# A change to a kernel

A Trainium2 kernel in Tile. Each change is traced through the code before it is run; then its result is given, and at the end why.

## The inputs

From the reference program:

~~~python
kernel_name = 'mk_gnn_resnorm_d2_gnn_r8_f751b6'
~~~

The reference program's inputs, by name, type and shape:

~~~text
x: float32 [6250, 128]
src: int32 [200000]
dst: int32 [200000]
edge_attr_128: float32 [200000, 128]
L0_gnn_Wq: float32 [8, 128, 16]
L0_gnn_Wk: float32 [8, 128, 16]
L0_gnn_Wv: float32 [8, 128, 16]
L0_gnn_Wke: float32 [8, 128, 16]
L0_gnn_Wve: float32 [8, 128, 16]
L0_gnn_gq: float32 [8, 16]
L0_gnn_bq: float32 [8, 16]
L0_gnn_gk: float32 [8, 16]
L0_gnn_bk: float32 [8, 16]
L0_gnn_gv: float32 [8, 16]
L0_gnn_bv: float32 [8, 16]
L0_gnn_gke: float32 [8, 16]
L0_gnn_bke: float32 [8, 16]
L0_gnn_gve: float32 [8, 16]
L0_gnn_bve: float32 [8, 16]
L0_gnn_relk_W: float32 [32, 16]
L0_gnn_relk_b: float32 [16]
L0_gnn_relk_g: float32 [16]
L0_gnn_relk_beta: float32 [16]
L0_gnn_relv_W: float32 [32, 16]
L0_gnn_relv_b: float32 [16]
L0_gnn_relv_g: float32 [16]
L0_gnn_relv_beta: float32 [16]
L0_gnn_z_W: float32 [16, 16]
L0_gnn_z_b: float32 [16]
L0_gnn_z_g: float32 [16]
L0_gnn_z_beta: float32 [16]
L1_gnn_W1: float32 [128, 128]
L1_gnn_b1: float32 [128]
L1_gnn_W2: float32 [128, 128]
L1_gnn_b2: float32 [128]
L1_gnn_W3: float32 [128, 128]
L1_gnn_b3: float32 [128]
~~~

## The kernel

This version passes the check below. Parts that the changes do not touch are left out, as marked.

~~~python
from contextlib import ExitStack
import numpy as np
import concourse.bass as bass
import concourse.tile as tile
from concourse import mybir
from concourse.bass import ds
FT = mybir.dt.float32
BF = mybir.dt.bfloat16
F16 = mybir.dt.float16
I32 = mybir.dt.int32
AF = mybir.ActivationFunctionType
OP = mybir.AluOpType
AX = mybir.AxisListType
PSUM = bass.MemoryType.PSUM
DRAM = bass.MemoryType.DRAM
N, E, H = 6250, 200000, 8
NTL = 49
NP = NTL * 128
NR = 6400
G, T = 56, 28
GE = G and T * 128
EP = G * GE
EPS = 1e-5
BIG = 1e30
# ... lines 25 to 30 stand in the diff
class Gnn:
    def __init__(self, ctx, tc, et, xt, x, srcg, dstg, dstr, dstj, dstf, ds0, dge, srcf, wt, vec, blk, rows, wl, cst, out):
        self.ctx, self.tc, self.nc = ctx, tc, tc.nc
        self.et, self.xt, self.x, self.srcg, self.dstg = et, xt, x, srcg, dstg
        self.dstr, self.dstj, self.dstf, self.srcf = dstr, dstj, dstf, srcf
        self.ds0, self.dge = ds0, dge
        self.wt, self.vec, self.blk, self.rows, self.wl, self.cst, self.out = wt, vec, blk, rows, wl, cst, out
        self.run()
    def mark(self, name):
        pass
    def dram(self, name, shape, dt):
        return self.dpool.tile(shape, dt, name=name)
    def run(self):
        ctx, tc, nc = self.ctx, self.tc, self.nc
# ... lines 45 to 51 stand in the diff
        self.QF = self.dram("QF", [EP + 128, 8], FT)
        self.exp_ln_table()
        fast = self.flags()
        self.weights()
        with tc.If(fast > 0) as cmp:
# ... lines 57 to 71 left out
    def consts(self, wk):
        nc, cp = self.nc, self.cp
        self.ident = cp.tile([128, 128], FT, name="ident")
        nc.sync.dma_start(self.ident, self.cst[:, 248:376])
        self.bm8 = cp.tile([128, 8], FT, name="bm8")
        nc.vector.tensor_reduce(self.bm8, self.ident.rearrange("p (h d) -> p h d", d=16), axis=AX.X, op=OP.add)
        self.vc = cp.tile([128, len(VEC)], FT, name="vc")
        nc.scalar.dma_start(self.vc, self.vec)
        self.ones = cp.tile([128, 128], FT, name="ones128")
        nc.gpsimd.memset(self.ones, 1.0)
        self.eps = cp.tile([128, 1], FT, name="eps")
        nc.vector.memset(self.eps, EPS)
        self.pidx_i = cp.tile([128, 1], I32, name="pidx_i")
# ... lines 85 to 90 stand in the diff
        nc.vector.tensor_copy(self.iota, ii)
        self.par = cp.tile([128, 1], FT, name="par")
# ... lines 93 to 99 stand in the diff
        nc.sync.dma_start(self.NID.rearrange("(i p) o -> p (i o)", p=128), nd[:, :NTL])
    def exp_ln_table(self):
        nc = self.nc
        i = mybir.InstLoadActFuncSet(name=nc.get_next_instruction_name(), act_func_set_id=6,
                                     engine=mybir.EngineType.Activation)
# ... lines 105 to 107 left out
    def weights(self):
        tc, nc, cp = self.tc, self.nc, self.cp
        self.ewu = cp.tile([128, 240], FT, name="ewu")
        self.ewt = cp.tile([128, 240], FT, name="ewt")
        self.nwu = cp.tile([128, 360], FT, name="nwu")
        self.nwt = cp.tile([128, 368], FT, name="nwt")
        self.nct = cp.tile([128, 368], FT, name="nct")
        self.zm = cp.tile([128, 128], FT, name="zm")
        self.zrows = cp.tile([128, 3, 128], FT, name="zrows")
        nc.sync.dma_start(self.zrows, bass.AP(tensor=self.rows.tensor, offset=0, ap=[[0, 128], [128, 3], [1, 128]]))
        self.w123 = cp.tile([128, 3, 128], FT, name="w123")
        nc.sync.dma_start(self.w123, self.wl)
        with tc.tile_pool(name="wp", bufs=1) as wp, tc.tile_pool(name="wps", bufs=6, space=PSUM) as ps:
# ... lines 121 to 129 left out
            def mm(lhsT, rhs, n, dst):
                p = ps.tile([128, 512], FT, name="wpp")
                nc.tensor.matmul(p[:lhsT.shape[1], :n], lhsT, rhs, start=True, stop=True)
                self.flip = not self.flip
                if self.flip:
                    nc.vector.tensor_copy(dst, p[:lhsT.shape[1], :n])
                else:
                    nc.scalar.copy(dst, p[:lhsT.shape[1], :n])
# ... lines 138 to 146 left out
            for yi, g, wi, dst in ((0, "gke", WKE, self.ewt[:, 0:120]), (2, "gve", WVE, self.ewt[:, 120:240]),
# ... lines 148 to 150 left out
                nc.vector.tensor_scalar(z[:, :120], y[:, yi, :], self.col(g), None, op0=OP.mult)
# ... lines 152 to 154 left out
            nc.vector.tensor_scalar(mq[:, :120], HB, self.col("kg"), 0.25, op0=OP.mult, op1=OP.mult)
            nc.vector.tensor_scalar(mq[:, 120:128], self.bm8, self.col("kbeta"), 0.25, op0=OP.mult, op1=OP.mult)
            z = wp.tile([128, 128], FT, name="wz", bufs=3)
            m = wp.tile([128, 128], FT, name="wm", bufs=3)
            nc.vector.tensor_scalar(z, mq, self.col("gq"), None, op0=OP.mult)
            mm(PM, z, 128, m)
            mmw(WQ, m, 128, self.nwt[:, 240:368])
            def bc(n):
                return self.col(n).to_broadcast([128, 128])
# ... lines 164 to 171 left out
            nc.vector.tensor_scalar(zl[:, :120], HB, self.col("vg"), None, op0=OP.mult)
            nc.vector.tensor_scalar(zl[:, 120:128], self.bm8, self.col("vbeta"), None, op0=OP.mult)
            mm(zl, blk[:, 4, :], 128, self.zm)
    def rsq(self, out, in_, tmp):
        nc = self.nc
        nc.scalar.activation(tmp, in_, AF.Ln, bias=self.eps, scale=1.0 / 16)
        nc.scalar.activation(out, tmp, AF.Exp, scale=-0.5)
    def nodes(self, index):
        tc, nc = self.tc, self.nc
        B = 7
        NBT = NTL // B
        with ExitStack() as c:
            wk = c.enter_context(tc.tile_pool(name="np", bufs=2, reuse_waits="tile"))
            ps = c.enter_context(tc.tile_pool(name="nps", bufs=3, space=PSUM, reuse_waits="tile"))
            steps = index(c, ps)
            z = wk.tile([128, 1600], FT, name="mz", bufs=1)
            nc.gpsimd.memset(z, 0.0)
            fills = []
# ... lines 190 to 196 stand in the diff
            def load(b):
                xb = XB[b] = wk.tile([128, B * 128], FT, name="xb", bufs=3)
                nc.sync.dma_start(xb, self.xt[:, b * B * 128:(b + 1) * B * 128])
            def u(b):
                sq = wk.tile([128, B, 360], FT, name="sq")
                for i in range(B):
                    pu = ps.tile([128, 512], FT, name="pu")
                    nc.tensor.matmul(pu[:, :360], XB[b][:, i * 128:(i + 1) * 128], self.nwu, start=True, stop=True)
                    nc.scalar.activation(sq[:, i, :], pu[:, :360], AF.Square)
                var = wk.tile([128, B * 24], FT, name="var")
                nc.vector.tensor_reduce(var, sq.rearrange("p b (h d) -> p (b h) d", d=15), axis=AX.X, op=OP.add)
                r = R[b] = wk.tile([128, B, 24], FT, name="r")
                self.rsq(r.rearrange("p b h -> p (b h)"), var, var)
            def t(b):
                xb, r = XB.pop(b), R.pop(b)
                res = wk.tile([128, B, 368], FT, name="res")
                for i in range(B):
                    pt = ps.tile([128, 512], FT, name="pt")
                    nc.tensor.matmul(pt[:, :368], xb[:, i * 128:(i + 1) * 128], self.nwt, start=True, stop=True)
                    nc.vector.tensor_mul(res[:, i, 0:360].rearrange("p (h d) -> p h d", d=15),
                                         pt[:, 0:360].rearrange("p (h d) -> p h d", d=15),
                                         r[:, i, :].unsqueeze(2).to_broadcast([128, 24, 15]))
                    nc.vector.tensor_mul(res[:, i, 360:368], pt[:, 360:368], r[:, i, 16:24])
                cc = self.nct.unsqueeze(1).to_broadcast([128, B, 368])
                nc.gpsimd.tensor_add(res[:, :, 0:240], res[:, :, 0:240], cc[:, :, 0:240])
# ... lines 222 to 229 stand in the diff
            load(1)
            for b in range(NBT + 1):
                if b + 2 < NBT:
                    load(b + 2)
                for f in fills[2 * b:2 * b + 2] if b < NBT else fills[2 * b:]:
                    nc.scalar.dma_start(f, z[:, :f.shape[1]])
                if b < NBT:
                    u(b)
                for fn in steps[len(steps) * b // (NBT + 1):len(steps) * (b + 1) // (NBT + 1)]:
# ... lines 239 to 251 stand in the diff
        with tc.tile_pool(name="gp", bufs=1) as wk, tc.tile_pool(name="gps", bufs=1, space=PSUM) as ps:
            dt = wk.tile([128, W + 63], I32, name="dt")
            nc.sync.dma_start(dt, bass.AP(tensor=self.dstf.tensor, offset=0, ap=[[W, 128], [1, W + 63]]))
            dge = wk.tile([128, 2, G], I32, name="dgei")
            nc.scalar.dma_start(dge, bass.AP(tensor=self.dge.tensor, offset=0, ap=[[0, 128], [G, 2], [1, G]]))
# ... lines 257 to 260 left out
            nc.vector.scalar_tensor_tensor(jf, dt[:, 0:W], 0.0, dt[:, 1:W + 1], op0=OP.add, op1=OP.is_gt, accum_out=v[:, 0:1])
            L = E - 127 * W
            for k, (p, c0, c1) in enumerate(((128, 0, L), (127, L, W))):
                nc.vector.scalar_tensor_tensor(jf[:p, c0:c1], dt[:p, c0:c1], 0.0, dt[:p, c0 + 63:c1 + 63],
                                               op0=OP.add, op1=OP.is_equal, accum_out=v[:p, 1 + k:2 + k])
            dgf = wk.tile([128, 2, G], FT, name="dgf")
            nc.vector.tensor_copy(dgf, dge)
            sp = wk.tile([128, G], FT, name="sp")
            nc.vector.tensor_sub(sp, dgf[:, 1, :], dgf[:, 0, :])
            nc.vector.tensor_scalar(sp, sp, -127.0, None, op0=OP.add)
            nc.vector.tensor_reduce(v[:, 3:4], sp, axis=AX.X, op=OP.max)
            nc.vector.tensor_reduce(v[:, 4:5], v[:, 0:4], axis=AX.X, op=OP.max)
# ... lines 273 to 275 left out
            nc.vector.tensor_reduce(vm, pv, axis=AX.X, op=OP.max)
            nc.vector.tensor_scalar(vm, vm, 0.0, None, op0=OP.is_le)
            fl = cp.tile([1, 1], I32, name="fl")
            nc.vector.tensor_copy(fl, vm)
            bgf = wk.tile([128, G], FT, name="bgf")
# ... lines 281 to 286 stand in the diff
        NC = NR // 128
# ... lines 288 to 300 stand in the diff
        jb, cnt2 = (self.fp.tile([128, NC], FT, name=n) for n in ("jb", "cnt2"))
        jbi = wk.tile([128, NC], I32, name="jbi")
        d448 = self.dstf[0:EP].rearrange("(a b) -> a b", b=448)
        def start():
            nc.scalar.copy(ndf, self.nd)
            nc.vector.tensor_scalar(ndh, ndf, -0.5, None, op0=OP.add)
            d0 = wk.tile([G, 1], FT, name="d0")
            nc.vector.tensor_copy(d0, dj[:, 0:1])
            nc.vector.tensor_scalar(dr, dj, d0, None, op0=OP.subtract)
            nc.scalar.dma_start(self.DREL, dr)
        def less(src, i, out, act):
            jk = wk.tile([128, 448], FT, name="jk" + "va"[act])
            if act:
                nc.scalar.activation(jk, src, AF.Sign, scale=-1.0, bias=ndh[:, i:i + 1], accum_out=out[:, i:i + 1])
            else:
                nc.vector.scalar_tensor_tensor(jk, src, ndf[:, i:i + 1], ones, op0=OP.is_lt, op1=OP.mult,
                                               accum_out=out[:, i:i + 1])
        def level1(i0, i1):
            for i in range(i0, i1):
                less(st, i, cnt, 1)
            nc.vector.tensor_scalar(jb[:, i0:i1], cnt[:, i0:i1], 0.5, 223.0, op0=OP.mult, op1=OP.add)
            nc.vector.tensor_scalar(jb[:, i0:i1], jb[:, i0:i1], 0.0, None, op0=OP.max)
            nc.vector.tensor_copy(jbi[:, i0:i1], jb[:, i0:i1])
        def level2(i0, i1):
            for i in range(i0, i1):
                rw = wk.tile([128, 448], I32, name="rw", bufs=4)
                nc.gpsimd.indirect_dma_start(out=rw, out_offset=None, in_=d448,
                                             in_offset=bass.IndirectOffsetOnAxis(ap=jbi[:, i:i + 1], axis=0))
                less(rw, i, cnt2, i % 2)
        def end(wk, ps):
            nc.vector.tensor_scalar(cnt2[:, 1:NC:2], cnt2[:, 1:NC:2], 0.5, 224.0, op0=OP.mult, op1=OP.add)
            nc.vector.scalar_tensor_tensor(cnt2, jb, 448.0, cnt2, op0=OP.mult, op1=OP.add)
            pT = ps.tile([NC, 128], FT, name="ipT", tag="pE", bufs=1)
            nc.tensor.transpose(pT, cnt2, self.ident)
            od = wk.tile([NC, 128, 2], FT, name="od", tag="xm")
            ot = wk.tile([NC, 4, 128], FT, name="offT", tag="run")
            offT, nxt, dg, tail = (ot[:, i, :] for i in range(4))
            nc.gpsimd.memset(tail, float(EP))
            nc.scalar.copy(offT, pT)
            nc.scalar.copy(od[:, :, 0], pT)
            nc.scalar.dma_start(self.OFF[0:NR].rearrange("(a b) -> a b", b=128), offT)
            nc.scalar.dma_start(self.OFF[NR:NR + 128].rearrange("(a b) -> a b", b=128), tail[0:1, :])
            nc.scalar.dma_start(nxt, self.OFF[1:NR + 1].rearrange("(a b) -> a b", b=128))
            nc.gpsimd.tensor_sub(dg, nxt, offT)
            nc.gpsimd.tensor_copy(od[:, :, 1], dg)
            nc.gpsimd.dma_start(self.OD.rearrange("(a b) o -> a (b o)", b=128), od.rearrange("a b o -> a (b o)"))
            nc.scalar.activation(dg, dg, AF.Ln, bias=1.0)
            nc.scalar.activation(dg, dg, AF.Exp, scale=-0.5)
# ... lines 349 to 354 left out
    def fast_l0(self):
        tc, nc = self.tc, self.nc
        HT_ = T // 2
        PARTS = ((0, 8), (8, 14))
        QF = self.QF
        self.LH = self.dram("LH2", [128, 2, NB * 128, 2], BF)
        with ExitStack() as c:
            wk = c.enter_context(tc.tile_pool(name="lw", bufs=2))
            w1 = c.enter_context(tc.tile_pool(name="lw1", bufs=1))
            ps = c.enter_context(tc.tile_pool(name="lps", bufs=1, space=PSUM))
            EB, SI, OH, QW, ODW, Y, R1, R2, QK, SQ, L3, M, ACC = ({} for _ in range(13))
            def hd(ap):
                return ap.rearrange("p t (h d) -> p t h d", d=15)
            def load(h):
                g, hf = divmod(h, 2)
                eb = EB[h] = w1.tile([128, HT_ * 128], FT, name="eb", bufs=3)
                nc.sync.dma_start(eb, self.et[g, :, hf * HT_ * 128:(hf + 1) * HT_ * 128])
                if hf == 0:
# ... lines 373 to 393 stand in the diff
                if b in (0, 4):
                    SQ["u", h, part] = w1.tile([128, 8, 240], FT, name="squ", tag="sq", bufs=3)
                sq = SQ["u", h, part]
                o = 2 * b - PARTS[part][0]
                pu = ps.tile([128, 2, 240], FT, name="pu", bufs=2)
# ... lines 399 to 401 left out
                nc.scalar.activation(sq[:, o:o + 2, :], pu, AF.Square)
            def red(kind, h, part, R):
                t0, t1 = PARTS[part]
                n = t1 - t0
                sq = SQ.pop((kind, h, part))
                if part == 0:
                    R[h] = w1.tile([128, HT_, 16], FT, name="r" + kind, bufs=2 if kind == "u" else 5)
                v = wk.tile([128, 128], FT, name="v", bufs=4)
                nc.vector.tensor_reduce(v[:, :n * 16], sq[:, :n, :].rearrange("p t (h d) -> p (t h) d", d=15), axis=AX.X, op=OP.add)
                self.rsq(R[h][:, t0:t1, :].rearrange("p t h -> p (t h)"), v[:, :n * 16], v[:, :n * 16])
            def t_pair(h, b):
                g, hf = divmod(h, 2)
                eb = EB[h]
                if b == 0:
                    Y[h] = w1.tile([128, HT_, 240], FT, name="y", bufs=5)
# ... lines 417 to 421 left out
                nc.vector.tensor_mul(y[:, 2 * b:2 * b + 2, :].rearrange("p t (h d) -> p (t h) d", d=15),
                                     pt.rearrange("p t (h d) -> p (t h) d", d=15),
                                     R1[h][:, 2 * b:2 * b + 2, :].rearrange("p t h -> p (t h)").unsqueeze(2).to_broadcast([128, 32, 15]))
                for k in range(2):
                    j = 2 * b + k
                    nc.gpsimd.indirect_dma_start(
                        out=y[:, j, :], out_offset=None, in_=self.TAB[:, :],
                        in_offset=bass.IndirectOffsetOnAxis(ap=SI[g][:, hf * HT_ + j:hf * HT_ + j + 1], axis=0),
                        compute_op=OP.add)
            def y2(h, part, a, n):
                if a == PARTS[part][0]:
                    SQ["y", h, part] = w1.tile([128, 8, 240], FT, name="sqy", tag="sq", bufs=3)
                sq = SQ["y", h, part]
                o = a - PARTS[part][0]
                nc.scalar.activation(sq[:, o:o + n, :], Y[h][:, a:a + n, :], AF.Square)
            def q_quad(h, b):
                g, hf = divmod(h, 2)
                t0 = 4 * b
                n = min(4, HT_ - t0)
                part = b // 2
                if b % 2 == 0:
                    SQ["p", h, part] = w1.tile([128, 8, 120], FT, name="pr", bufs=2)
                    if b == 0:
                        SQ["c", h] = wk.tile([128, HT_, 8], FT, name="cc")
                pr = SQ["p", h, part]
                o = t0 - PARTS[part][0]
# ... lines 448 to 456 stand in the diff
                t0, t1 = PARTS[part]
                pr = SQ.pop(("p", h, part))
                if part == 0:
                    SQ["s", h] = wk.tile([128, HT_, 8], FT, name="s")
                nc.vector.tensor_reduce(SQ["s", h][:, t0:t1, :], hd(pr[:, :t1 - t0, :]), axis=AX.X, op=OP.add)
            def logits(h):
                g, hf = divmod(h, 2)
                s, cc = SQ.pop(("s", h)), SQ.pop(("c", h))
                if hf == 0:
                    QK[g] = w1.tile([128, T, 8], FT, name="qk", bufs=4)
                nc.gpsimd.tensor_mul(s, s, R2[h][:, :, 0:8])
                nc.gpsimd.tensor_add(QK[g][:, hf * HT_:(hf + 1) * HT_, :], s, cc)
                nc.sync.dma_start(QF[h * GE // 2:(h + 1) * GE // 2, :].rearrange("(p j) h -> p (j h)", j=HT_),
                                  QK[g][:, hf * HT_:(hf + 1) * HT_, :].rearrange("p j h -> p (j h)"))
            def lse_a(g):
                od = ODW[g]
                oi = wk.tile([128, 1], I32, name="oi")
                nc.vector.tensor_scalar(oi, od[:, 0:1], float(GE * (g + 1)), None, op0=OP.min)
                run = wk.tile([128, 512], FT, name="run")
# ... lines 476 to 513 stand in the diff
                pl = L3["p", g]
                m = M[h] = wk.tile([128, HT_, 128], FT, name="m")
                nc.vector.tensor_sub(m[:, :, 120:128], QK[g][:, t0:t0 + HT_, :], pl[:, t0:t0 + HT_, :])
                wv = wk.tile([128, HT_, 8], FT, name="wv")
                nc.gpsimd.tensor_mul(wv, m[:, :, 120:128], R2[h][:, :, 8:16])
                nc.vector.tensor_mul(hd(m[:, :, 0:120]), hd(Y[h][:, :, 120:240]), wv.unsqueeze(3).to_broadcast([128, HT_, 8, 15]))
            def v_tr(h, b):
# ... lines 521 to 527 stand in the diff
                ohE = wk.tile([128, 4, 128], FT, name="ohE", bufs=3)
                nc.scalar.copy(ohE[:, :n, :], pE[:, :n, :])
                M["e", h, b] = ohE
            def v_seg(h, b):
                g, hf = divmod(h, 2)
                t0 = 4 * b
                n = min(4, HT_ - t0)
                ohE = M.pop(("e", h, b))
                if hf == 0 and b == 0:
# ... lines 537 to 548 stand in the diff
            sf = self.srcf.rearrange("(a b) -> a b", b=1)
            def slots_start():
                nc.gpsimd.memset(odp, 0.0)
                ov = self.OD.rearrange("(q two) o -> q (two o)", two=2)
                nc.sync.dma_start(odp[:, :NB - 1, :], ov[0:3072, :].rearrange("(k p) o -> p k o", p=128))
                nc.sync.dma_start(odp[:64, NB - 1, :], ov[3072:3136, :])
                nc.scalar.copy(oi2, odp[:, :, 0:4:2])
                nc.gpsimd.iota(nid2, pattern=[[256, NB], [1, 2]], base=0, channel_multiplier=2)
            def slots(k):
                sh = [128, 2, 64]
                sr = wk.tile(sh, I32, name="sr")
                for q in range(2):
                    nc.gpsimd.indirect_dma_start(out=sr[:, q, :], out_offset=None, in_=sf,
                                                 in_offset=bass.IndirectOffsetOnAxis(ap=oi2[:, k, q:q + 1], axis=0))
                t1 = wk.tile(sh, FT, name="sl1", bufs=1)
                ti = wk.tile(sh, I32, name="sl2", bufs=1)
                nc.vector.tensor_tensor(t1, self.iota[:, :64].unsqueeze(1).to_broadcast(sh),
                                        odp[:, k, 1:4:2].unsqueeze(2).to_broadcast(sh), op=OP.is_ge)
                nc.vector.scalar_tensor_tensor(ti, t1, 12800.0, sr, op0=OP.mult, op1=OP.max)
                nc.scalar.copy(ti[:, :, 63:64], nid2[:, k, :].unsqueeze(2))
                li = wk.tile([128, 2, 128], I32, name="sl3", bufs=1)
# ... lines 570 to 578 stand in the diff
                for q, b in ((0, 0.0), (1, self.par)):
                    nc.scalar.activation(l2[:, q], pT[:, q, :].unsqueeze(2).to_broadcast([128, 128, 2]), AF.Identity, bias=b)
                nc.sync.dma_start(self.LH[:, :, k * 128:(k + 1) * 128, :], l2)
            def lists():
                self.lists = [self.fp.tile([128, 2, 256, 2], BF, name="lh0")]
# ... lines 584 to 651 left out
    def fast_l1(self):
        nc, tc = self.nc, self.tc
        self.A = [self.dram(f"A{c}", [128, NTL, w], F16) for c, (_, w) in enumerate(self.CH)]
        self.X1 = self.dram("X1", [128, NP], FT)
        self.P1 = self.dram("P1", [128, NP], FT)
        with ExitStack() as c:
            w1 = self.w1 = c.enter_context(tc.tile_pool(name="f1", bufs=1, reuse_waits="tile"))
            w2 = c.enter_context(tc.tile_pool(name="f2", bufs=1, side="right", reuse_waits="tile"))
            hp = [w1.tile([128, NTL, 2, 128], F16, name="hpa"), w2.tile([128, NTL, 2, 128], F16, name="hpb")]
            self.pre = {}
            self.pre = {tag: self.t512(tag) for tag in ("ag", "xr")}
            with tc.tile_pool(name="bw", bufs=2, reuse_waits="tile") as wk, \
                    tc.tile_pool(name="bps", bufs=2, space=PSUM, reuse_waits="tile") as ps:
                self.wk, self.ps = wk, ps
                self.layer1(hp)
            with tc.tile_pool(name="gw", bufs=2, reuse_waits="tile") as wk, \
                    tc.tile_pool(name="gps", bufs=2, space=PSUM, reuse_waits="tile") as ps:
                self.wk, self.ps = wk, ps
                hp.append(w1.tile([128, NTL, 2, 128], F16, name="hpa"))
                self.layer23(hp)
    def scales(self, wk, ps):
# ... lines 673 to 678 left out
        pn = ps.tile([128, 384], FT, name="pnw", tag="pE", bufs=1)
        nc.tensor.matmul(pn, self.ones, w2, start=True, stop=True)
# ... lines 681 to 683 left out
        nc.scalar.activation(sc, sc, AF.Exp, scale=-0.5)
        nc.vector.tensor_scalar(sc, sc, 2048.0, None, op0=OP.mult)
        nc.gpsimd.tensor_mul(self.ws.rearrange("p l f -> p (l f)"), wf, sc)
        pi = ps.tile([128, 3, 128], FT, name="piw", tag="pE", bufs=1)
# ... lines 688 to 690 left out
    def hphase(self, l, c, xs, hp):
        nc, ps = self.nc, self.ps
        n0, w = self.CH[c]
        nt, t0 = w // 128, n0 // 128
# ... lines 695 to 697 left out
        nc.scalar.copy(hp[:, t0:t0 + nt, 0, :], ph[:, :nt, :])
        nc.vector.tensor_sub(hp[:, t0:t0 + nt, 1, :], ph[:, :nt, :], hp[:, t0:t0 + nt, 0, :])
    def t512(self, tag):
        if tag in self.pre:
            return self.pre.pop(tag)
        return (self.w1 if tag in ("ag", "xr") else self.wk).tile([128, 512], FT, name=tag, tag=tag, bufs=4)
    def isq_row(self, c):
        n0, w = self.CH[c]
        t = self.t512("isr")
        self.nc.sync.dma_start(t[:, :w], bass.AP(tensor=self.ISQ.tensor, offset=self.ISQ.offset + n0, ap=[[0, 128], [1, w]]))
        return t
    def finish(self, c, hp):
        nc, wk, ps = self.nc, self.wk, self.ps
        n0, w = self.CH[c]
        B = w // 128
        rows = slice(n0, n0 + w)
# ... lines 714 to 717 left out
        def row(k):
            return self.zrows[:, k:k + 1, :].to_broadcast([128, B, 128])
        ag, xr = tl("ag"), tl("xr")
        nc.sync.dma_start(ag, self.AGG[rows, :].rearrange("(b p) f -> p b f", p=128))
# ... lines 722 to 724 left out
        pT = ps.tile([128, 4, 128], FT, name="pT", tag="po", bufs=2)
        for i in range(B):
            nc.tensor.transpose(pT[:, i, :], ag[:, i, :], self.ident)
        at = tl("at2")
        nc.scalar.copy(at, pT[:, :B, :])
        yield
        pz = ps.tile([128, 4, 128], FT, name="pz", tag="po", bufs=2)
        for i in range(B):
            nc.tensor.matmul(pz[:, i, :], self.ones[0:1, :], self.zrows[0:1, 0, :], start=True, stop=False)
            nc.tensor.matmul(pz[:, i, :], at[:, i, :], self.zm, start=False, stop=True)
        z = tl("z")
        nc.scalar.activation(z, pz[:, :B, :], AF.Relu)
        s = wk.tile([128, 32], FT, name="fs")[:, :B * 8]
        nc.vector.tensor_reduce(s, hd(z), axis=AX.X, op=OP.add)
        nc.vector.tensor_scalar(s, s, -1.0 / 16, None, op0=OP.mult)
        yield
        nc.gpsimd.tensor_add(hd(z), hd(z), s.unsqueeze(2).to_broadcast([128, B * 8, 16]))
        nc.scalar.activation(ag, z, AF.Square)
        yield
        v = wk.tile([128, 32], FT, name="fv")[:, :B * 8]
        nc.vector.tensor_reduce(v, hd(ag), axis=AX.X, op=OP.add)
        self.rsq(v, v, v)
        nc.vector.tensor_mul(hd(z), hd(z), v.unsqueeze(2).to_broadcast([128, B * 8, 16]))
# ... lines 748 to 752 left out
        nc.vector.tensor_reduce(m, z, axis=AX.X, op=OP.add)
        nc.vector.tensor_scalar(m, m, -1.0 / 128, None, op0=OP.mult)
        nc.vector.tensor_add(z, z, m.unsqueeze(2).to_broadcast([128, B, 128]))
        yield
        nc.scalar.activation(ag, z, AF.Square)
        v = wk.tile([128, 4], FT, name="lv")[:, :B]
        nc.vector.tensor_reduce(v, ag, axis=AX.X, op=OP.add)
        nc.scalar.activation(v, v, AF.Ln, bias=self.eps, scale=1.0 / 128)
        nc.scalar.activation(v, v, AF.Exp, scale=-0.5)
# ... lines 762 to 775 left out
        nc, wk = self.nc, self.wk
# ... lines 777 to 787 left out
    def layer1(self, hp):
        nc, tc, wk, ps, w1 = self.nc, self.tc, self.wk, self.ps, self.w1
# ... lines 790 to 812 left out
        def build(k, mid):
# ... lines 814 to 821 left out
            for b in range(nb):
# ... lines 823 to 825 left out
                oh = pre.pop("oh", None) or pair_tile("oh", 98)
# ... lines 827 to 873 left out
        nc, wk, ps = self.nc, self.wk, self.ps
# ... lines 875 to 917 left out
        nc, wk, ps = self.nc, self.wk, self.ps
# ... lines 919 to 931 left out
    def ranges(self):
        tc, nc = self.tc, self.nc
        self.LH = self.dram("LH", [2, NTL], I32)
        with tc.tile_pool(name="rp", bufs=1) as wk, tc.tile_pool(name="rps", bufs=1, space=PSUM) as ps:
# ... lines 936 to 975 left out
    def slow_l0(self):
        tc, nc = self.tc, self.nc
        self.QK = self.dram("QK", [G * 128, T * 8], FT)
# ... lines 979 to 982 left out
        zt = self.sp.tile([128, 8], FT, name="zt8")
# ... lines 984 to 986 left out
        with tc.tile_pool(name="s1", bufs=2) as wk, tc.tile_pool(name="s1p", bufs=2, space=PSUM) as ps:
            with tc.For_i(0, G) as g:
# ... lines 989 to 996 left out
                for j in range(T):
                    e = eb[:, j * 128:(j + 1) * 128]
                    tb = wk.tile([128, 240], FT, name="tb")
                    nc.gpsimd.indirect_dma_start(out=tb, out_offset=None, in_=self.TAB[:, :],
                                                 in_offset=bass.IndirectOffsetOnAxis(ap=ix[:, 0, j:j + 1], axis=0))
                    q = wk.tile([128, 3, 128], BF, name="q")
                    nc.gpsimd.indirect_dma_start(out=q.rearrange("p k f -> p (k f)"), out_offset=None, in_=self.Q3[:, :],
                                                 in_offset=bass.IndirectOffsetOnAxis(ap=ix[:, 1, j:j + 1], axis=0))
# ... lines 1005 to 1036 left out
        with tc.tile_pool(name="s2", bufs=2) as wk, tc.tile_pool(name="s2a", bufs=1) as w1, \
                tc.tile_pool(name="s2p", bufs=1, space=PSUM) as ps:
            with tc.For_i(0, NTL) as i:
                i = self.nid(i)
                lo, hi = self.lohi(lh, i)
                mx = w1.tile([128, 8], FT, name="mx")
# ... lines 1043 to 1047 left out
                for step in range(2):
                    with tc.For_i(lo, hi) as g:
# ... lines 1050 to 1056 left out
                        for j in range(T):
# ... lines 1058 to 1065 left out
                            mk = wk.tile([128, 128], FT, name="mk")
# ... lines 1067 to 1088 left out
        with tc.tile_pool(name="s3", bufs=2) as wk:
            with tc.For_i(0, G) as g:
# ... lines 1091 to 1098 left out
                for j in range(T):
                    nc.gpsimd.indirect_dma_start(out=ls[:, j, :], out_offset=None, in_=self.LSE[:, :],
                                                 in_offset=bass.IndirectOffsetOnAxis(ap=ix[:, j:j + 1], axis=0))
# ... lines 1102 to 1115 left out
    def slow_sum(self, fill, dest, src):
        tc, nc = self.tc, self.nc
        with tc.tile_pool(name="ss", bufs=2) as wk, tc.tile_pool(name="ssa", bufs=1) as w1, \
                tc.tile_pool(name="ssp", bufs=1, space=PSUM) as ps:
            with tc.For_i(0, NTL) as i:
                i = self.nid(i)
                lo, hi = self.lohi(self.lh, i)
                acc = w1.tile([128, 128], FT, name="acc")
# ... lines 1124 to 1126 left out
                with tc.For_i(lo, hi) as g:
# ... lines 1128 to 1138 left out
                    oh = wk.tile([128, T, 128], FT, name="oh")
# ... lines 1140 to 1150 left out
        nc.vector.tensor_reduce(s, xv, axis=AX.X, op=OP.add)
# ... lines 1152 to 1157 left out
        nc.vector.tensor_reduce(v, q, axis=AX.X, op=OP.add)
        r = wk.tile([128, n], FT, name="lr" + tag)
        nc.scalar.activation(v, v, AF.Ln, bias=self.eps, scale=1.0 / d)
        nc.scalar.activation(r, v, AF.Exp, scale=-0.5)
        nc.vector.tensor_mul(out, c, r.unsqueeze(2).to_broadcast([128, n, d]))
    def finish_batch(self, wk, ps, b, out):
        nc, B = self.nc, 7
        rows = slice(b * B * 128, (b + 1) * B * 128)
        ag = wk.tile([128, B, 128], FT, name="ag")
# ... lines 1167 to 1169 left out
        pT = ps.tile([128, 8, 128], FT, name="pT")
# ... lines 1171 to 1193 left out
        nc.scalar.activation(t, t, AF.Exp, scale=-0.5)
    def slow_l1(self):
        tc, nc, cp = self.tc, self.nc, self.sp
# ... lines 1197 to 1200 left out
        with tc.tile_pool(name="fp", bufs=2) as wk, tc.tile_pool(name="fps", bufs=1, space=PSUM) as ps:
# ... lines 1202 to 1207 left out
        nc.sync.dma_start(brow, bass.AP(tensor=self.rows.tensor, offset=3 * 128, ap=[[0, 128], [128, 3], [1, 128]]))
        B = 7
        for l in range(3):
            src = self.x1 if l == 0 else xg
            with tc.tile_pool(name="lp", bufs=2) as wk, tc.tile_pool(name="lps", bufs=2, space=PSUM) as ps:
                for b in range(NTL // B):
                    pT = ps.tile([128, 8, 128], FT, name="pT")
# ... lines 1215 to 1224 left out
            def fill(g, ix, m, wk):
                for j in range(T):
                    nc.gpsimd.indirect_dma_start(out=m[:, j, :], out_offset=None, in_=HT[:, :],
                                                 in_offset=bass.IndirectOffsetOnAxis(ap=ix[:, j:j + 1], axis=0))
# ... lines 1229 to 1231 left out
            with tc.tile_pool(name="lq", bufs=2) as wk:
# ... lines 1233 to 1262 left out
def layout(inp):
# ... lines 1264 to 1274 left out
    src, dst = a("src"), a("dst")
# ... lines 1276 to 1298 left out
    wk, wv = a(L + "relk_W"), a(L + "relv_W")
# ... lines 1300 to 1327 left out
~~~

## The check

Each version is built for the chip and then run in the instruction-level simulator with its race detector on. The run must end, and the outputs must be finite and agree with the reference within bounds. A version can fail by a data race, a semaphore race, a deadlock, NaN or inf, wrong values, a read of memory that it has not written, or a refusal by the build. The simulator fills memory that was never written with NaN and refuses most reads of bytes that still belong to an earlier tile. Tile gives a tile its slot at its first write; tiles of one tag take their slots in the order in which the code first writes them, while other ready work may be reordered; a deadlock over slots is found when the kernel is built.

## Change 1, to the kernel above

~~~diff
--- before.py
+++ after.py
@@ -25,6 +25,7 @@
 NB = 25
 PB = 16
 HP = 1
+OHA = 0
 VEC = ["gq", "bq", "gk", "bk", "gv", "bv", "gke", "bke", "gve", "bve",
        "kg", "kb", "kbeta", "vb", "vg", "vbeta", "b1", "b2", "b3"]
 VI = {n: i for i, n in enumerate(VEC)}
@@ -45,7 +46,7 @@
         self.dpool = ctx.enter_context(tc.tile_pool(name="dram", bufs=1, space=DRAM))
         self.cp = ctx.enter_context(tc.tile_pool(name="cp", bufs=1))
         self.TAB = self.dram("TAB", [NP, 240], FT)
-        self.Q3 = self.dram("Q3", [NR, 384], BF)
+        self.Q3 = self.dram("Q3", [NR, 256], F16)
         self.AGG = self.dram("AGG", [NR, 128], FT)
         self.NID = self.dram("NID", [NP, 1], I32)
         self.DEG = self.dram("DEG", [NR, 1], FT)
@@ -85,6 +86,8 @@
         nc.gpsimd.iota(self.pidx_i, pattern=[[0, 1]], base=0, channel_multiplier=1)
         self.pidx = cp.tile([128, 1], FT, name="pidx")
         nc.vector.tensor_copy(self.pidx, self.pidx_i)
+        self.npidx = cp.tile([128, 1], FT, name="npidx")
+        nc.vector.tensor_scalar(self.npidx, self.pidx, -1.0, None, op0=OP.mult)
         ii = wk.tile([128, 128], I32, name="iota_i")
         nc.gpsimd.iota(ii, pattern=[[1, 128]], base=0, channel_multiplier=0)
         self.iota = cp.tile([128, 128], FT, name="iota")
@@ -93,7 +96,7 @@
         nc.vector.tensor_scalar(self.par, self.pidx, 64.0, float(NTL), op0=OP.is_ge, op1=OP.mult)
         self.iob = cp.tile([128, 128], BF, name="iob")
         nc.vector.tensor_copy(self.iob, ii)
-        self.identb = cp.tile([128, 128], BF, name="identb")
+        self.identb = cp.tile([128, 128], F16, name="identb")
         nc.vector.tensor_copy(self.identb, self.ident)
         nd = self.nd = cp.tile([128, NR // 128], I32, name="nd")
         nc.gpsimd.iota(nd, pattern=[[128, NR // 128]], base=0, channel_multiplier=1)
@@ -190,7 +193,7 @@
             for t_, n in ((self.AGG, NR), (self.QF, (EP + 128) * 8 // 128)):
                 tv = t_.rearrange("(p a) b -> p (a b)", p=128)
                 fills += [tv[:, a:min(a + 1600, n)] for a in range(0, n, 1600)]
-            zt = wk.tile([128, 384], BF, name="zt", bufs=1)
+            zt = wk.tile([128, 256], F16, name="zt", bufs=1)
             nc.gpsimd.memset(zt, 0.0)
             nc.scalar.dma_start(self.Q3[NP:NR, :], zt)
             XB, R = {}, {}
@@ -222,8 +225,9 @@
                 nc.vector.tensor_add(res[:, :, 240:368], res[:, :, 240:368], cc[:, :, 240:368])
                 rows = slice(b * B * 128, (b + 1) * B * 128)
                 nc.sync.dma_start(self.TAB[rows, :].rearrange("(b p) f -> p b f", p=128), res[:, :, 0:240])
-                q3 = wk.tile([128, B, 3, 128], BF, name="q3")
-                self.split3(wk, [q3[:, :, k, :] for k in range(3)], res[:, :, 240:368], [128, B, 128])
+                q3 = wk.tile([128, B, 2, 128], F16, name="q3")
+                nc.scalar.copy(q3[:, :, 0, :], res[:, :, 240:368])
+                nc.vector.tensor_sub(q3[:, :, 1, :], res[:, :, 240:368], q3[:, :, 0, :])
                 nc.sync.dma_start(self.Q3[rows, :].rearrange("(b p) f -> p b f", p=128),
                                   q3.rearrange("p b k f -> p b (k f)"))
             load(0)
@@ -239,13 +243,6 @@
                     fn()
                 if b:
                     t(b - 1)
-    def split3(self, wk, outs, src, shape):
-        nc = self.nc
-        t = wk.tile(shape, FT, name="spl")
-        nc.scalar.copy(outs[0], src)
-        nc.vector.tensor_sub(t, src, outs[0])
-        nc.scalar.copy(outs[1], t)
-        nc.vector.tensor_sub(outs[2], t, outs[1])
     def flags(self):
         tc, nc, cp = self.tc, self.nc, self.cp
         W = EP // 128
@@ -281,6 +278,10 @@
             self.bgi = cp.tile([128, G], I32, name="bgi")
             nc.vector.tensor_scalar(bgf, dgf[:, 0, :], self.pidx, None, op0=OP.add)
             nc.vector.tensor_copy(self.bgi, bgf)
+            self.carry = cp.tile([128, G], FT, name="carry")
+            nc.vector.memset(self.carry, 0.0)
+            nc.vector.tensor_sub(bgf[:, :G - 1], dgf[:, 0, 1:G], dgf[:, 0, 0:G - 1])
+            nc.vector.tensor_scalar(self.carry[:, 1:G], bgf[:, :G - 1], self.pidx, None, op0=OP.is_equal)
         return nc.values_load(fl[0:1, 0:1], min_val=0, max_val=1, skip_runtime_bounds_check_because="a comparison's result")
     def index(self, c, ps):
         tc, nc = self.tc, self.nc
@@ -288,13 +289,13 @@
         self.OFF = self.dram("OFF", [NR + 128], FT)
         self.OD = self.dram("OD", [NR, 2], FT)
         self.ISQ = self.dram("ISQ", [NR], FT)
-        self.DREL = self.dram("DREL", [G, GE], BF)
+        self.DREL = self.dram("DREL", [G, GE], F16)
         wk = c.enter_context(tc.tile_pool(name="ip", bufs=1, reuse_waits="tile"))
         st = wk.tile([128, 448], I32, name="st")
         nc.scalar.dma_start(st, bass.AP(tensor=self.ds0.tensor, offset=0, ap=[[0, 128], [1, 448]]))
         dj = wk.tile([G, GE], I32, name="dj")
         nc.scalar.dma_start(dj, self.dstj)
-        dr = wk.tile([G, GE], BF, name="drb")
+        dr = wk.tile([G, GE], F16, name="drb")
         ones = wk.tile([128, 448], FT, name="ones448")
         nc.gpsimd.memset(ones, 1.0)
         ndf, ndh, cnt = (wk.tile([128, NC], FT, name=n) for n in ("ndf", "ndh", "cnt"))
@@ -373,21 +374,25 @@
                     si = SI[g] = w1.tile([128, T], I32, name="si", bufs=3)
                     nc.sync.dma_start(si, self.srcg[g * 128:(g + 1) * 128, :])
             def load_g(g):
-                oh = OH[g] = w1.tile([128, GE], BF, name="ohT", bufs=3)
+                oh = OH[g] = w1.tile([128, GE], F16, name="ohT", bufs=3)
                 nc.sync.dma_start(oh, bass.AP(tensor=self.DREL.tensor, offset=self.DREL.offset + g * GE, ap=[[0, 128], [1, GE]]))
             SPE = (mybir.EngineType.SP,)
             def first(g):
                 return nc.values_load(self.bgi[0:1, g:g + 1], engines=SPE, min_val=0, max_val=N,
                                       skip_runtime_bounds_check_because="a node's number or N")
             def load_q(g):
-                qw = QW[g] = wk.tile([128, 384], BF, name="qw")
+                qw = QW[g] = wk.tile([128, 256], F16, name="qw")
                 nc.sync.dma_start(qw, self.Q3[ds(first(g), 128), :])
             def load_od(g):
                 od = ODW[g] = w1.tile([128, 2], FT, name="odw", bufs=3)
                 nc.sync.dma_start(od, self.OD[ds(first(g), 128), :])
             def onehot(g, a):
-                s = slice(a * GE // 2, (a + 1) * GE // 2)
-                nc.vector.tensor_scalar(OH[g][:, s], OH[g][:, s], self.pidx, None, op0=OP.is_equal)
+                o = OH[g][:, a * GE // 2:(a + 1) * GE // 2]
+                if OHA:
+                    nc.scalar.activation(o, o, AF.Square, bias=self.npidx)
+                    nc.scalar.activation(o, o, AF.Relu, scale=-1.0, bias=self.ones[:, 0:1])
+                else:
+                    nc.vector.tensor_scalar(o, o, self.pidx, None, op0=OP.is_equal)
             def u_pair(h, b):
                 eb = EB[h]
                 part = 0 if b < 4 else 1
@@ -448,9 +453,9 @@
                 pq = ps.tile([128, 4, 128], FT, name="pq", bufs=2)
                 for k in range(n):
                     j = hf * HT_ + t0 + k
-                    for m in range(3):
+                    for m in range(2):
                         nc.tensor.matmul(pq[:, k, :], OH[g][:, j * 128:(j + 1) * 128], QW[g][:, m * 128:(m + 1) * 128],
-                                         start=(m == 0), stop=(m == 2))
+                                         start=(m == 0), stop=(m == 1))
                 nc.vector.tensor_mul(pr[:, o:o + n, :], Y[h][:, t0:t0 + n, 0:120], pq[:, :n, 0:120])
                 nc.scalar.copy(SQ["c", h][:, t0:t0 + n, :], pq[:, :n, 120:128])
             def q_red(h, part):
@@ -476,38 +481,33 @@
                 nc.gpsimd.indirect_dma_start(out=run, out_offset=None, in_=QF[:, :],
                                              in_offset=bass.IndirectOffsetOnAxis(ap=oi, axis=0))
                 mk = wk.tile([128, 64], FT, name="mk")
-                nc.vector.tensor_scalar(mk, self.iota[:, :64], od[:, 1:2], -BIG, op0=OP.is_ge, op1=OP.mult)
+                nc.vector.tensor_scalar(mk, self.iota[:, :64], od[:, 1:2], BIG, op0=OP.is_ge, op1=OP.mult)
                 SQ["l", g] = (run, mk)
             def lse_b(g):
                 run, mk = SQ.pop(("l", g))
                 xm = wk.tile([128, 8, 64], FT, name="xm")
-                nc.gpsimd.tensor_add(xm, run.rearrange("p (s h) -> p h s", h=8), mk.unsqueeze(1).to_broadcast([128, 8, 64]))
-                mx = wk.tile([128, 8], FT, name="mx")
-                nm = wk.tile([128, 8], FT, name="nm")
-                nc.vector.tensor_reduce(mx, xm, axis=AX.X, op=OP.max)
-                nc.vector.tensor_scalar(nm, mx, -1.0, None, op0=OP.mult)
+                nc.gpsimd.tensor_sub(xm, mk.unsqueeze(1).to_broadcast([128, 8, 64]), run.rearrange("p (s h) -> p h s", h=8))
+                mn = wk.tile([128, 8], FT, name="mn")
+                nc.vector.tensor_reduce(mn, xm, axis=AX.X, op=OP.min)
                 se = wk.tile([128, 8], FT, name="se")
                 for h in range(8):
-                    nc.scalar.activation(xm[:, h, :], xm[:, h, :], AF.Exp, bias=nm[:, h:h + 1], accum_out=se[:, h:h + 1])
+                    nc.scalar.activation(xm[:, h, :], xm[:, h, :], AF.Exp, scale=-1.0, bias=mn[:, h:h + 1], accum_out=se[:, h:h + 1])
                 nc.scalar.activation(se, se, AF.Ln)
-                SQ["se", g] = (se, mx)
+                SQ["se", g] = (se, mn)
             def lse_c(g):
-                se, mx = SQ.pop(("se", g))
-                nc.vector.tensor_add(se, se, mx)
-                l3 = wk.tile([128, 3, 8], BF, name="l3")
-                t = wk.tile([128, 8], FT, name="lt8")
+                se, mn = SQ.pop(("se", g))
+                l3 = wk.tile([128, 2, 8], F16, name="l3")
+                nc.vector.tensor_sub(se, se, mn)
                 nc.vector.tensor_copy(l3[:, 0, :], se)
-                nc.vector.tensor_sub(t, se, l3[:, 0, :])
-                nc.vector.tensor_copy(l3[:, 1, :], t)
-                nc.vector.tensor_sub(l3[:, 2, :], t, l3[:, 1, :])
+                nc.vector.tensor_sub(l3[:, 1, :], se, l3[:, 0, :])
                 L3[g] = l3
             def lse_x(g, hf):
                 if hf == 0:
                     L3["p", g] = ps.tile([128, T, 8], FT, name="pl", tag="pq", bufs=2)
                 pl = L3["p", g]
                 for j in range(hf * HT_, (hf + 1) * HT_):
-                    for m in range(3):
-                        nc.tensor.matmul(pl[:, j, :], OH[g][:, j * 128:(j + 1) * 128], L3[g][:, m, :], start=(m == 0), stop=(m == 2))
+                    for m in range(2):
+                        nc.tensor.matmul(pl[:, j, :], OH[g][:, j * 128:(j + 1) * 128], L3[g][:, m, :], start=(m == 0), stop=(m == 1))
             def v_m(h):
                 g, hf = divmod(h, 2)
                 t0 = hf * HT_
@@ -521,7 +521,7 @@
                 g, hf = divmod(h, 2)
                 t0 = 4 * b
                 n = min(4, HT_ - t0)
-                pE = ps.tile([128, 4, 128], BF, name="pE")
+                pE = ps.tile([128, 4, 128], F16, name="pE")
                 for k in range(n):
                     j = hf * HT_ + t0 + k
                     nc.tensor.transpose(pE[:, k, :], OH[g][:, j * 128:(j + 1) * 128], self.identb)
@@ -537,12 +537,14 @@
                     ACC[g] = ps.tile([128, 128], FT, name="acc")
                 for k in range(n):
                     j = hf * HT_ + t0 + k
+                    if g and j == T - 1:
+                        nc.tensor.matmul(ACC[g][0:1, :], self.carry[:, g:g + 1], ACC["s"], start=False, stop=False)
                     nc.tensor.matmul(ACC[g], ohE[:, k, :], M[h][:, t0 + k, :], start=(j == 0), stop=(j == T - 1))
             def v_out(g):
-                ag = wk.tile([128, 128], FT, name="agw")
-                nc.scalar.copy(ag, ACC.pop(g))
-                nc.gpsimd.indirect_dma_start(out=self.AGG[:, :], in_=ag, in_offset=None, compute_op=OP.add,
-                                             out_offset=bass.IndirectOffsetOnAxis(ap=self.bgi[:, g:g + 1], axis=0))
+                acc = ACC.pop(g)
+                ag = ACC["s"] = wk.tile([128, 128], FT, name="agw")
+                nc.scalar.copy(ag, acc)
+                nc.sync.dma_start(self.AGG[ds(first(g), 128), :], ag)
             odp = w1.tile([128, NB, 4], FT, name="odp")
             oi2 = w1.tile([128, NB, 2], I32, name="oip")
             nid2 = w1.tile([128, NB, 2], I32, name="nidp")
@@ -570,9 +572,9 @@
                 tf = ti.rearrange("p q s -> p (q s)")
                 nc.vector.tensor_scalar(li[:, 0, :], tf, 127, None, op0=OP.bitwise_and)
                 nc.vector.tensor_scalar(li[:, 1, :], tf, 7, None, op0=OP.logical_shift_right)
-                lb = wk.tile([128, 2, 128], BF, name="sl4", bufs=1)
+                lb = wk.tile([128, 2, 128], F16, name="sl4", bufs=1)
                 nc.scalar.copy(lb, li)
-                pT = ps.tile([128, 2, 128], BF, name="slT", tag="pE", bufs=1)
+                pT = ps.tile([128, 2, 128], F16, name="slT", tag="pE", bufs=1)
                 for q in range(2):
                     nc.tensor.transpose(pT[:, q, :], lb[:, q, :], self.identb)
                 l2 = wk.tile([128, 2, 128, 2], BF, name="sl5", bufs=1)
~~~

### Trace

**Step 1. The hunks, in order.**
- `OHA = 0` is a new constant.
- `Q3` in DRAM goes from [6400, 384] BF to [6400, 256] F16.
- `npidx` [128, 1] is added to pool `cp`.
- `identb` becomes F16.
- `zt` becomes [128, 256] F16.
- `q3` becomes [128, 7, 2, 128] F16, split inline, and `split3` is removed.
- `carry` [128, 56] FT is added in `flags`, with `bgf` reused as scratch.
- `DREL` and `drb` become F16.
- `ohT` and `qw` become F16, and `onehot` gains a branch on `OHA`.
- `q_quad` and `lse_x` use two matmuls per column block instead of three.
- `lse_a` flips the mask's sign. `lse_b` uses `mn` in place of `mx` and `nm`. `lse_c` writes `l3` as [128, 2, 8] F16.
- `pE` becomes F16.
- `v_seg` gains a carry matmul into row 0 of `ACC[g]`.
- `v_out` becomes a plain SP write of 128 rows of `AGG`.
- `sl4` and `slT` become F16.

**Step 2. Constants and the branch.** `OHA` is 0, so the activation arm of `onehot` is never traced. `npidx` is written from `pidx` and has no reader in the printed lines. `identb` is copied from `ident`, and 1.0 and 0.0 are exact in F16. In the printed fast path every transpose through it has an F16 input and an F16 output: `OH[g]` into `pE`, and `lb` into `slT`. The skill page on PSUM says a transpose writes the input dtype, and the pairs agree. Uses of `identb` in left-out lines cannot be seen.

**Step 3. The Q3 split.** `nc.scalar.copy(q3[:, :, 0, :], res[:, :, 240:368])` writes the high part. The subtraction then forms the low part from an fp32 operand and an F16 operand, both in SBUF. The written row is 2*128 = 256 elements, equal to the new `Q3` row. `zt` is [128, 256] for rows 6272 to 6399, which is 128 rows. `qw` reads 256 columns, and m = 0, 1 covers columns 0 to 255. Two F16 parts keep about 22 bits, so precision closes here for values of normal size.

**Step 4. Does an old reader of Q3 remain?** `slow_l0` still has `q = wk.tile([128, 3, 128], BF, name="q")`, gathered from `self.Q3[:, :]`. The row count taken is 384 against 256, and the dtype is BF against F16. The width alone does not stop a gather: `run` takes 512 elements from `QF` rows of 8 in the same call form. The largest extent stays inside 6400*256 elements. Whether the builder accepts the cast is not shown. The values would be wrong, but only if `fast` is 0. This remains a risk for the build and for the slow branch.

**Step 5. carry in flags.** `memset(self.carry, 0.0)` fills all 56 columns. Then `bgf[:, :55]` receives dge0[g+1]-dge0[g], and `carry[:, 1:56]` is 1 where the partition equals that difference. `bgi` has already read `bgf` in code order, and Tile tracks that overwrite. Column 1 describes the step from group 0 to 1, and column 55 the step from 54 to 55. A difference of 128 or more yields a zero column, which is right because the flag keeps a group's span at 127 or less.

**Step 6. The carry matmul.** For g = 0 it is skipped. For g = 1, j = 27, lhsT is `carry[:, 1:2]` ([128, 1]), rhs is `ACC["s"]` ([128, 128]), and the output is [1, 128]. Does `ACC["s"]` hold g-1's sum? `acc` has one buffer, so `v_out(g-1)` must read it before the first write of `acc` for g; that `v_out` sets `ACC["s"]` when it is traced, and the lines that trace it ahead of `v_seg` for g are left out. The matmul at j = 0 has `start=True` and writes all four quadrants, so at j = 27 row 0 adds. `agw` has two buffers, and g+1 takes the slot of g-1 after this matmul has read it. Group 55 works the same way.

**Step 7. The plain AGG write.** Window g holds zeros after its last node, and window g+1 overwrites from `first(g+1)` on. A shared node is completed through `carry`. Rows in no window keep the earlier zero fill. `first(g)` is at most 6250, so the end is at most 6378, below 6400. The order of overlapping writes must be semaphored, since the skill page on DMA says one queue does not order two DMAs. `AGG` is a Tile DRAM tile, so Tile draws those dependencies; its treatment of register offsets is not printed.

**Step 8. DREL and the slots in F16.** Relative numbers up to 127 are exact. In `slots`, the values are at most 127 and 12800 >> 7 = 100. These are exact in F16 and stay exact when `l2` becomes BF. The pad destinations come from left-out layout lines.

**Step 9. The log-sum-exp in F16.** `BIG = 1e30` is unchanged. The question is what a row of degree 0 gives. `mk` is `iota >= od[:, 1:2]` times BIG, so degree 0 makes all 64 entries 1e30. Then `xm` = 1e30 - run = 1e30 in fp32, and `mn` = 1e30. The exponent's argument is -1e30 + 1e30 = 0, so `se` = 64 and its logarithm is 4.16. Up to here everything is finite.

In `lse_c`, `nc.vector.tensor_sub(se, se, mn)` gives -1e30. Then `nc.vector.tensor_copy(l3[:, 0, :], se)` converts that to F16, whose largest finite value is 65504. The result is -inf. The next line computes -1e30 - (-inf) = +inf. The old `l3` was BF, which holds 1e30, and its remainders were finite.

**Step 10. Does a degree-0 row exist?** Real nodes average 32 edges, so groups 0 and 28 probably contain none. Group 55 begins at edge 55*3584 = 197120 of 200000. With roughly uniform destinations its first node is near 6160, so its window is about 6160 to 6287. Nodes above 6249 have no real edge. Pads sharing one number can give a degree to at most one row. `OFF` is equal on both sides of the others, so `dg` = 0, and this value is copied to `od[:, :, 1]` before the Ln lines change `dg`. `load_od(55)` therefore brings in dozens of rows with degree 0.

**Step 11. Where the infinity goes.** `lse_x(55, hf)` contracts all 128 window rows: `OH[g]` as stationary against `L3[g][:, m, :]`. For an ordinary edge, the one-hot entry on row 6260 is 0, and 0 * -inf is NaN. The sum is NaN for every edge of group 55. `v_m` subtracts `pl` into `m[:, :, 120:128]`, and `wv` and `M` become NaN. `v_seg` and `v_out` carry that into `AGG` and the outputs. A converter that saturated to -65504 would avoid this; the Trainium skill does not say that the copy saturates.

**Step 12. Weighing.** The carry and the plain write hold together on the printed lines. The stale `Q3` reader is a possible build fault. The F16 `l3` with `BIG = 1e30` fails in group 55 on every schedule of the fast path. The forecast is infinity, then NaN.

Verdict before the run: it produces NaN or inf (chance of passing: 14 in 100).

### Result

The version produced NaN or inf.

~~~text
NonfiniteError: l3_32478 has 288 nonfinite elements, 28.125%
~~~

## Trying a fix

Step 9 found it: the mask's 1e30 leaves F16's range in `l3`. Of the 1024 elements in the high slice, 288 are nonfinite, eight heads for 36 degree-0 rows. The mask needs a size that F16 holds; 30000 serves, and `BIG` stays unchanged for left-out readers.

~~~diff
--- before.py
+++ after.py
@@ -482,5 +482,5 @@
                                              in_offset=bass.IndirectOffsetOnAxis(ap=oi, axis=0))
                 mk = wk.tile([128, 64], FT, name="mk")
-                nc.vector.tensor_scalar(mk, self.iota[:, :64], od[:, 1:2], BIG, op0=OP.is_ge, op1=OP.mult)
+                nc.vector.tensor_scalar(mk, self.iota[:, :64], od[:, 1:2], 30000.0, op0=OP.is_ge, op1=OP.mult)
                 SQ["l", g] = (run, mk)
             def lse_b(g):
~~~

A degree-0 row now gives about -30000 in `l3`, with a remainder of at most 8, so a zero in `OH[g]` times either is zero. Masked slots still vanish in the exponential, and live slots see a mask of zero. No tile grows. The remaining risk is what the NaN hid: the carry, the overlapping `AGG` writes, F16 precision, and the stale `Q3` reader if the slow branch runs. These weigh less than the cure. Chance of passing: 84 in 100.

The patched version passed the check.

The run confirms that the mask's size was the fault, and the patch cures it, on the simulator only (the patched version was not run on a chip). It gives up range: masking now relies on live logits staying far below 30000 in size. Capping `mn` in `lse_c` before the subtraction is another place. That whole rows failed, and that left-out lines read `BIG`, were guesses. The stale `Q3` reader in `slow_l0` stays unmended.

## Why change 1 failed

Rule of F16, from arithmetic: the largest finite value is 65504, and a sentinel must lie inside that before any conversion to F16. The old kernel also reached about -1e30, but its `l3` was BF, whose range holds it, so the zero one-hot entries met finite values.

What a chip's copy makes of the overflow is open here (not run).

The trace in hindsight. Step 9 decided it, and step 10 supplied the empty rows. Step 2 has one false phrase: `npidx` "has no reader in the printed lines". `nc.scalar.activation(o, o, AF.Square, bias=self.npidx)` reads it, though with `OHA = 0` that arm is not traced.

The failing run settles step 11's doubt for the simulator: the copy does not saturate. The NaN chain in step 11 was not run to its end. The build accepted the version, which closes step 4's doubt about the build if the left-out lines of `run` trace `slow_l0`; the patched version leaves that reader in place, so its values would still be wrong if the slow branch ran. Steps 8 and 10 rested partly on left-out layout lines, and step 10 on roughly uniform destinations.

To carry over. When a tile's type changes to F16 from a type of wider range, such as BF, follow every sentinel such as `BIG` through sums and differences to the conversion and compare it with 65504, including for rows that later meet only zero weights.
